# A change to a kernel

A Trainium2 kernel in Tile. Each change is traced through the code before it is run; then its result is given, and at the end why.

## The inputs

The reference program's inputs, by name, type and shape:

~~~text
x: float32 [4096, 512]
adj: int32 [4096, 4096]
L0_gnn_WQ: float32 [512, 512]
L0_gnn_WK: float32 [512, 512]
L0_gnn_WV: float32 [512, 512]
L0_gnn_we: float32 [1, 64]
L0_gnn_be: float32 [1]
L1_gnn_W_self: float32 [512, 512]
L1_gnn_b_self: float32 [512]
L1_gnn_W_nb: float32 [512, 512]
L1_gnn_b_nb: float32 [512]
L1_gnn_W_comb: float32 [1024, 512]
L1_gnn_b_comb: float32 [512]
~~~

## The kernel

This version passes the check below. Parts that the changes do not touch are left out, as marked.

~~~python
from contextlib import ExitStack
import concourse.bass as bass
import concourse.tile as tile
from concourse import mybir
from concourse.bass import ds, ts
from concourse.masks import make_identity
from concourse._compat import with_exitstack
F32 = mybir.dt.float32
BF16 = mybir.dt.bfloat16
I32 = mybir.dt.int32
AF = mybir.ActivationFunctionType
ALU = mybir.AluOpType
AX = mybir.AxisListType
PSUM = bass.MemoryType.PSUM
DRAM = bass.MemoryType.DRAM
P = 128
D = 512
NC = D // P
H = 8
HD = D // H
EPS = 1e-5
NEG = -1.0e30
FLOOR = -1.0e29
TIE = -(2.0**-25)
def layernorm(nc, pool, x, xn, n):
    st = pool.tile([P, n, 6], F32, tag="ln_st", name="ln_st")
    mv = pool.tile([P, n, 2], F32, tag="ln_mv", name="ln_mv")
# ... lines 28 to 30 left out
    v = pool.tile([P, n], F32, tag="ln_v", name="ln_v")
    nc.vector.tensor_scalar(v, mv[:, :, 1], EPS, None, ALU.add)
    s = pool.tile([P, n], F32, tag="ln_s", name="ln_s")
    nc.scalar.activation(s, v, AF.Sqrt)
    r = pool.tile([P, n], F32, tag="ln_r", name="ln_r")
    nc.vector.reciprocal(r, s)
    c = pool.tile([P, n], F32, tag="ln_c", name="ln_c")
# ... lines 38 to 45 left out
def split3(nc, pool, src, d1, d2, d3, shape):
    nc.scalar.copy(d1, src)
    r = pool.tile(shape, F32, tag="split_r", name="split_r")
    nc.vector.tensor_tensor(r, src, d1, ALU.subtract)
    nc.scalar.copy(d2, r)
    nc.vector.tensor_tensor(d3, r, d2, ALU.subtract)
# ... lines 52 to 69 left out
):
    nc = tc.nc
    N = x.shape[0]
    KT = N // P
    TB = 4
    NB = KT // TB
    CH = 512
    NCH = N // CH
    HALF = N // 2
    G8 = 8
    NG = KT // G8
    GPH = NG // 2
    QCH = 1024
    dram = ctx.enter_context(tc.tile_pool(name="dram", bufs=1, space=DRAM))
    qT_d = dram.tile([2, KT, P, 2, P], F32, tag="qT_d", name="qT_d")
    kT_d = dram.tile([2, P, N], F32, tag="kT_d", name="kT_d")
    vS_d = dram.tile([P, KT, 4, 3, HD], BF16, tag="vS_d", name="vS_d")
    mT_d = dram.tile([KT, P, KT, P], BF16, tag="mT_d", name="mT_d")
    x1_d = dram.tile([N, D], F32, tag="x1_d", name="x1_d")
    cpool = ctx.enter_context(tc.tile_pool(name="const", bufs=1))
    ident = cpool.tile([P, P], F32, tag="ident", name="ident")
    make_identity(nc, ident)
    identb = cpool.tile([P, P], BF16, tag="identb", name="identb")
    nc.vector.tensor_copy(identb, ident)
    deg = cpool.tile([P, KT, N // QCH], F32, tag="deg", name="deg")
    with ExitStack() as l0:
        rpool = l0.enter_context(tc.tile_pool(name="resident", bufs=1))
        kT = rpool.tile([P, 2, N], F32, tag="kT", name="kT")
        vS = rpool.tile([P, KT, 4, 3, HD], BF16, tag="vS", name="vS")
        e_all = rpool.tile([P, KT, H], F32, tag="e_all", name="e_all")
        with ExitStack() as pa:
            wp = pa.enter_context(tc.tile_pool(name="w", bufs=1))
            ap = pa.enter_context(tc.tile_pool(name="a", bufs=2))
            pst = pa.enter_context(tc.tile_pool(name="pst", bufs=2, space=PSUM))
            psm = pa.enter_context(tc.tile_pool(name="psm", bufs=4, space=PSUM))
            pse = pa.enter_context(tc.tile_pool(name="pse", bufs=1, space=PSUM))
            def load_x(b):
                xt = ap.tile([P, TB, D], F32, tag="xt", name="xt")
                nc.sync.dma_start(
                    xt, x[ds(b * TB * P, TB * P), :].rearrange("(t p) f -> p t f", p=P)
                )
                return xt
            nxt = load_x(0)
            ws = []
            for name, w in (("wq", wqT), ("wk", wkT), ("wv", wvT)):
                t = wp.tile([P, NC, D], F32, tag=name, name=name)
# ... lines 116 to 118 left out
            web = wp.tile([P, 2], F32, tag="web", name="web")
            nc.gpsimd.memset(web, 0.0)
            for j in range(2):
                nc.gpsimd.dma_start(
                    web[j * HD : (j + 1) * HD, j : j + 1], we.rearrange("o d -> d o")
                )
            beb = wp.tile([P, 1], F32, tag="beb", name="beb")
            nc.gpsimd.dma_start(beb, be.rearrange("(o d) -> o d", o=1).to_broadcast([P, 1]))
            for b in range(NB):
                xt = nxt
                if b + 1 < NB:
                    nxt = load_x(b + 1)
                xn = ap.tile([P, TB, D], F32, tag="xn", name="xn")
                layernorm(nc, ap, xt, xn, TB)
                hT = ap.tile([P, NC, TB * P], F32, tag="hT", name="hT")
                for t in range(TB):
                    pt = pst.tile([P, NC, P], F32, tag="pt", name="pt")
# ... lines 136 to 138 left out
                qst = ap.tile([P, NC, TB * P], F32, tag="qst", name="qst")
                kst = ap.tile([P, 2, TB * P], F32, tag="kst", name="kst")
                for w_s, isq in ((wq_s, True), (wk_s, False)):
                    for e in range(NC):
                        pm = psm.tile([P, TB * P], F32, tag="pm", name="pm")
# ... lines 144 to 165 left out
                vst = ap.tile([P, TB, 4, 3, HD], BF16, tag="vst", name="vst")
                for t in range(TB):
                    pm = psm.tile([P, H, HD], F32, tag="pm", name="pv")
# ... lines 169 to 176 left out
                    for g in range(2):
                        dst = vS[:, b * TB + t] if g == 0 else vst[:, t]
                        split3(
                            nc, ap, pm[:, 4 * g : 4 * g + 4, :],
                            dst[:, :, 0, :], dst[:, :, 1, :], dst[:, :, 2, :],
                            [P, 4, HD],
                        )
                    pe = pse.tile([P, H], F32, tag="pe", name="pe")
# ... lines 185 to 196 left out
        with ExitStack() as pb:
            bp = pb.enter_context(tc.tile_pool(name="b", bufs=2))
            b3 = pb.enter_context(tc.tile_pool(name="b3", bufs=3))
            ps_s = pb.enter_context(tc.tile_pool(name="ps_s", bufs=2, space=PSUM))
            ps_t = pb.enter_context(tc.tile_pool(name="ps_t", bufs=2, space=PSUM))
            ps_a = pb.enter_context(tc.tile_pool(name="ps_a", bufs=2, space=PSUM))
            def load_tile(g, qt):
                qT = bp.tile([P, 2, P], F32, tag="qT", name="qT")
                nc.sync.dma_start(qT, qT_d[g, qt])
                xg = bp.tile([P, 2 * P], F32, tag="xg", name="xg")
                nc.sync.dma_start(xg, x[ts(qt, P), ts(g, 2 * P)])
                am = bp.tile([P, N], BF16, tag="am", name="am")
                for j in range(N // QCH):
                    at = b3.tile([P, QCH], I32, tag="adj", name="adj")
# ... lines 211 to 215 left out
            def mask_out(qt, am):
                for j in range(N // QCH):
                    mk = bp.tile([P, QCH], BF16, tag="mk", name="mk")
                    nc.vector.tensor_scalar(
                        mk, am[:, ts(j, QCH)], -1.0, None, ALU.is_ge, ALU.add,
                        accum_out=deg[:, qt, j : j + 1],
                    )
                    pt = ps_t.tile([P, G8, P], BF16, tag="pt", name="ptm")
                    for i in range(G8):
                        nc.tensor.transpose(pt[:, i, :], mk[:, ts(i, P)], identb)
                    mT = bp.tile([P, G8, P], BF16, tag="mT", name="mT")
                    nc.scalar.copy(mT, pt)
                    nc.gpsimd.dma_start(mT_d[qt, :, ts(j, G8), :], mT)
            def compare(u, s, hf):
                S, m = u["S"][s], u["m"][s]
                hd = b3.tile([P, HALF], BF16, tag="hd", name="hd")
                nc.vector.tensor_scalar(
                    hd, S[:, ts(hf, HALF)], m[:, 1:2], TIE, ALU.subtract, ALU.is_ge
                )
                u["hd"][s, hf] = hd
            def scores(u, j):
                g, qt, pr = u["at"]
                for s in range(2):
                    pss = ps_s.tile([P, CH], F32, tag=f"ps{s}", name=f"ps{s}")
                    u["ps"][s] = pss
                    nc.tensor.matmul(
                        pss,
                        u["qT"][s * HD : (s + 1) * HD, pr, :],
                        kT[s * HD : (s + 1) * HD, pr, ts(j, CH)],
                        start=True,
                        stop=True,
                    )
                for s in range(2):
                    h = 4 * g + 2 * pr + s
                    nc.scalar.activation(
# ... lines 251 to 253 left out
                        bias=e_all[:, qt, h : h + 1],
                        scale=HD**-0.5,
                    )
            def rowmax(u, hf):
# ... lines 258 to 269 left out
            def transposed(u, k):
                s, gi = divmod(k, NG)
                hd = u["hd"][s, gi // GPH]
                pt = ps_t.tile([P, G8, P], BF16, tag="pt", name="pt")
# ... lines 274 to 277 left out
                hT = b3.tile([P, G8, P], BF16, tag="hdT", name="hdT")
# ... lines 279 to 283 left out
            def values(u, k, hT):
                g, qt, pr = u["at"]
                s, gi = divmod(k, NG)
                if gi == 0:
                    u["av"] = ps_a.tile([P, 3 * HD], F32, tag="av", name="av")
# ... lines 289 to 297 left out
                if gi == NG - 1:
                    nc.vector.tensor_reduce(
                        u["o"][:, ts(2 * pr + s, HD)],
                        u["av"].rearrange("p (t d) -> p d t", t=3),
                        AX.X,
                        ALU.add,
                    )
                    if pr == 1 and s == 1:
                        xo = bp.tile([P, 2 * P], F32, tag="xo", name="xo")
                        nc.vector.scalar_tensor_tensor(
                            xo, u["o"], 1.0 / H, u["xg"], ALU.mult, ALU.add
                        )
                        nc.gpsimd.dma_start(x1_d[ts(qt, P), ts(g, 2 * P)], xo)
            tiles = [(g, qt) for g in range(2) for qt in range(KT)]
            loaded = load_tile(*tiles[0])
            prev = None
            NK = 2 * NG
            for ti in range(len(tiles) + 1):
                for pr in range(2):
                    u = None
                    if ti < len(tiles):
                        g, qt = tiles[ti]
                        if pr == 0:
                            qT, xg, am = loaded
                            o = bp.tile([P, 2 * P], F32, tag="o", name="o")
                        if g == 1 and qt == 0:
                            nc.sync.dma_start(kT[:, pr, :], kT_d[pr])
                        u = {
                            "at": (g, qt, pr), "qT": qT, "xg": xg, "am": am, "o": o,
                            "S": [b3.tile([P, N], F32, tag="S", name="S") for _ in range(2)],
                            "m": [b3.tile([P, 2], F32, tag=f"m{s}", name=f"m{s}") for s in range(2)],
# ... lines 329 to 364 left out
    with ExitStack() as l1:
        rp = l1.enter_context(tc.tile_pool(name="l1res", bufs=1))
        rdeg = rp.tile([P, KT], F32, tag="rdeg", name="rdeg")
# ... lines 368 to 370 left out
        Gs = rp.tile([P, KT, 3, D], BF16, tag="Gs", name="Gs")
        R = rp.tile([P, KT, D], F32, tag="R", name="R")
        with ExitStack() as pf:
            fp = pf.enter_context(tc.tile_pool(name="fold", bufs=1))
            pst = pf.enter_context(tc.tile_pool(name="pst1", bufs=2, space=PSUM))
            psm = pf.enter_context(tc.tile_pool(name="psm1", bufs=4, space=PSUM))
            wS = fp.tile([P, NC, D], F32, tag="wS", name="wS")
            wN = fp.tile([P, NC, D], F32, tag="wN", name="wN")
            bb = fp.tile([P, D], F32, tag="bb", name="bb")
            nc.sync.dma_start(bb, bcomb.rearrange("(o d) -> o d", o=1).to_broadcast([P, D]))
            with tc.tile_pool(name="foldtmp", bufs=1) as ft:
                for k, (wT, bias, dst) in enumerate(((wselfT, bself, wS), (wnbT, bnb, wN))):
                    wt = ft.tile([P, NC, D], F32, tag="wt", name="wt")
                    nc.sync.dma_start(wt, wT.rearrange("(c p) f -> p c f", p=P))
                    wc = ft.tile([P, NC, D], F32, tag="wc", name="wc")
                    nc.sync.dma_start(wc, wcomb[ts(k, D), :].rearrange("(c p) f -> p c f", p=P))
                    bc = ft.tile([P, NC], F32, tag="bc", name="bc")
                    nc.sync.dma_start(bc, bias.rearrange("(c p) -> p c", p=P))
                    bw = ft.tile([P, NC, P], F32, tag="bw", name="bw")
                    for c in range(NC):
                        nc.vector.tensor_copy(bw[:, c, :], bc[:, c : c + 1].to_broadcast([P, P]))
                    for i in range(NC):
                        pm = psm.tile([P, D], F32, tag="pm", name="pmw")
# ... lines 394 to 399 left out
                    pm = psm.tile([P, D], F32, tag="pm", name="pmb")
# ... lines 401 to 405 left out
            fq = pf.enter_context(tc.tile_pool(name="f2", bufs=2))
            for qt in range(KT):
                xt = fq.tile([P, 1, D], F32, tag="xt", name="xt1")
                nc.sync.dma_start(xt[:, 0, :], x1_d[ts(qt, P), :])
                xn = fq.tile([P, 1, D], F32, tag="xn", name="xn1")
                layernorm(nc, fq, xt, xn, 1)
                pt = pst.tile([P, NC, P], F32, tag="pt", name="pt1")
                for c in range(NC):
                    nc.tensor.transpose(pt[:, c, :], xn[:, 0, ts(c, P)], ident)
                hT = fq.tile([P, NC, P], F32, tag="hT", name="hT1")
                nc.scalar.activation(hT, pt, AF.Relu)
                pg = psm.tile([P, D], F32, tag="pm", name="pg")
                pr_ = psm.tile([P, D], F32, tag="pm", name="pr")
# ... lines 419 to 425 left out
        with ExitStack() as pc:
            cp = pc.enter_context(tc.tile_pool(name="c", bufs=3))
            psc = pc.enter_context(tc.tile_pool(name="psc", bufs=2, space=PSUM))
            for qt in range(KT):
                mT = cp.tile([P, KT, P], BF16, tag="mT1", name="mT1")
                nc.sync.dma_start(mT, mT_d[qt])
                x1 = cp.tile([P, D], F32, tag="x1", name="x1")
                nc.sync.dma_start(x1, x1_d[ts(qt, P), :])
                pa_ = psc.tile([P, D], F32, tag="agg", name="agg")
# ... lines 435 to 440 left out
                y = cp.tile([P, D], F32, tag="y", name="y")
# ... lines 442 to 446 left out
SEG = 256
NPL = 4096 // SEG
LIST = 24
LEV = 4
BINS = 32
META = 64
M_PEN = LIST
M_DEG = 2 * LIST
M_LN = M_DEG + 1
M_RD = M_LN + 2
ROW = D + META
M_X = ROW
ROWX = ROW + D
CAPS = (24, 15, 14, 13, 12, 12, 12, 11, 11, 11, 10, 10, 10, 10, 9, 9,
        9, 9, 9, 8, 8, 8, 8, 8, 7, 7, 7, 7, 6, 6, 6, 5)
GRP = 4
GMAX = 10
DENSE = 8
MAGIC = 0x5F3759DF
def stats_of(nc, pool, x, mv):
    st = pool.tile([P, 6], F32, tag="st_s", name="st_s")
    nc.vector.bn_stats(st, x)
    nc.vector.bn_aggr(mv, st)
def newton(nc, pool, v, r, n, steps):
    c = pool.tile([P, n], F32, tag="nw_c", name="nw_c")
    for _ in range(steps):
        nc.vector.tensor_tensor(c, r, r, ALU.mult)
        nc.vector.tensor_tensor(c, c, v, ALU.mult)
        nc.vector.tensor_scalar(c, c, -0.5, 1.5, ALU.mult, ALU.add)
        nc.vector.tensor_tensor(r, r, c, ALU.mult)
# ... lines 477 to 479 left out
):
    nc = tc.nc
    N = x.shape[0]
    KT = N // P
    TB = 2
    NB = KT // TB
    dram = ctx.enter_context(tc.tile_pool(name="sdram", bufs=1, space=DRAM))
    K_d = dram.tile([N + P, ROWX], F32, tag="K_d", name="K_d")
    V_d = dram.tile([N * H, HD], F32, tag="V_d", name="V_d")
    G_d = dram.tile([N + P, D], F32, tag="G_d", name="G_d")
    W_d = dram.tile([N, SEG], F32, tag="W_d", name="W_d")
    X1_d = dram.tile([N, D], F32, tag="X1_d", name="X1_d")
    cp = ctx.enter_context(tc.tile_pool(name="sconst", bufs=1))
    ident = cp.tile([P, P], F32, tag="sid", name="sid")
    make_identity(nc, ident)
    identb = cp.tile([P, P], BF16, tag="sidb", name="sidb")
    beb = cp.tile([P, 1], F32, tag="sbe", name="sbe")
    hio = cp.tile([P, H], F32, tag="hio", name="hio")
    nc.gpsimd.iota(hio, [[1, H]], base=0, channel_multiplier=0, allow_small_or_imprecise_dtypes=True)
    ones = cp.tile([P, P], F32, tag="s1", name="s1")
    nc.vector.memset(ones, 1.0)
    flags = cp.tile([P, KT], F32, tag="flags", name="flags")
    nc.vector.memset(flags, 0.0)
    nfl = [0]
    def flag_col():
        nfl[0] += 1
        return flags[:, nfl[0] - 1 : nfl[0]]
    perm = cp.tile([P, KT], I32, tag="perm", name="perm")
    sidx = cp.tile([P, KT, LIST], I32, tag="sidx", name="sidx")
    smeta = cp.tile([P, KT, 8], F32, tag="smeta", name="smeta")
    cnts = cp.tile([P, KT], F32, tag="cnts", name="cnts")
    bb = cp.tile([P, D], F32, tag="sbb", name="sbb")
    wp = ctx.enter_context(tc.tile_pool(name="sw", bufs=1))
    EARLY_V = list(range(1, KT - 1, 2))
    late_v = [t for t in range(KT) if t not in EARLY_V]
    RING = 3
    room = wp.tile([P, KT * D], F32, tag="hT_R", name="hTall")
    def hT(t):
        k = RING + late_v0.index(t) if t in late_v0 else EARLY_V.index(t) % RING
        return room[:, ts(k, D)].rearrange("p (c q) -> p c q", q=P)
# ... lines 520 to 522 left out
    def load_w(name, w, tag):
        t = wp.tile([P, NC, D], F32, tag=tag, name=name)
        nc.sync.dma_start(t, w.rearrange("(c p) f -> p c f", p=P))
        ws[name] = t
    V_w = V_d.rearrange("(n h) d -> n (h d)", h=H)
    def project(dst, h, w):
        for c in range(NC):
            nc.tensor.matmul(dst, h[:, c, :], w[:, c, :], start=(c == 0), stop=(c == NC - 1))
    with ExitStack() as pa:
        pa.enter_context(tc.manual_schedule())
        lp = pa.enter_context(tc.tile_pool(name="sl", bufs=1))
        li = pa.enter_context(ExitStack())
        ap = li.enter_context(tc.tile_pool(name="sa", bufs=2))
        l3 = pa.enter_context(ExitStack())
        a3 = l3.enter_context(tc.tile_pool(name="sa3", bufs=4))
        pst = pa.enter_context(tc.tile_pool(name="spst", bufs=2, space=PSUM))
        psm = pa.enter_context(tc.tile_pool(name="spsm", bufs=4, space=PSUM))
        psw = pa.enter_context(tc.tile_pool(name="spsw", bufs=2, space=PSUM))
        XB = 4
        st = [dict() for _ in range(KT)]
        def load_x(t):
            xt = ap.tile([P, D], F32, tag="xt", name="xt", bufs=10)
            nc.sync.dma_start(xt, x[ts(t, P), :])
            st[t]["x"] = xt
        def load_adj(t):
            halves = []
            for j in range(2):
                k = (2 * t + j) % 7
                if k < 4:
                    at = a3.tile([P, N // 2], I32, tag="adjt", name="adjt")
                else:
                    at = spare[:, ts(k - 4, N // 2)].bitcast(I32)
                nc.sync.dma_start(at, adj[ts(t, P), ts(j, N // 2)])
                halves.append(at)
            st[t]["adj"] = halves
        def no_self(t):
            j, c = divmod(t * P, N // 2)
            blk = st[t]["adj"][j][:, c : c + P]
            st[t]["own"] = ap.tile([P, P], I32, tag="own", name="own", bufs=3)
            nc.gpsimd.affine_select(
                out=st[t]["own"], in_=blk, pattern=[[1, P]], compare_op=ALU.is_equal, fill=0,
                base=0, channel_multiplier=-1,
            )
            nc.gpsimd.affine_select(
                out=blk, in_=blk, pattern=[[1, P]], compare_op=ALU.not_equal, fill=0,
                base=0, channel_multiplier=-1,
            )
        web = lp.tile([P, HD], F32, tag="swe", name="swe")
        bcs = [cp.tile([P, NC], F32, tag=f"bc{k}", name="bc") for k in range(2)]
        for t in range(XB):
            load_x(t)
        nc.scalar.dma_start(web, we.to_broadcast([P, HD]))
        load_w("wk", wkT, "w_a")
        load_adj(0)
# ... lines 577 to 581 left out
        planes = lp.tile([P, NPL, P], BF16, tag="planes", name="planes")
        for s in range(NPL):
            nc.vector.tensor_scalar(planes[:, s, :], ident, float(2 ** (s + 8)), None, ALU.mult)
        meta = lp.tile([P, KT, META], F32, tag="meta", name="meta")
        nc.gpsimd.memset(meta, 0.0)
        jrow = lp.tile([P, SEG], BF16, tag="jrow", name="jrow")
        nc.gpsimd.iota(jrow, [[1, SEG]], base=0, channel_multiplier=0, allow_small_or_imprecise_dtypes=True)
        sgb = lp.tile([P, 1], F32, tag="sgb", name="sgb")
# ... lines 590 to 593 left out
        zero = lp.tile([P, D], F32, tag="s0", name="s0")
        nc.gpsimd.memset(zero, 0.0)
        top = lp.tile([P, KT, LIST], F32, tag="top", name="top")
        degs = lp.tile([P, KT, 2], F32, tag="degs", name="degs")
        selfs = lp.tile([P, KT], F32, tag="selfs", name="selfs")
        slot0 = lp.tile([P, KT], F32, tag="slot0", name="slot0")
        tri = lp.tile([P, P], BF16, tag="tri", name="tri")
        onesb = lp.tile([P, P], BF16, tag="onesb", name="onesb")
        binv = lp.tile([P, BINS, KT], F32, tag="binv", name="binv")
        pio = lp.tile([P, P], F32, tag="pio", name="pio")
        pcol = lp.tile([P, 1], F32, tag="pcol", name="pcol")
        def pads():
            for c in range(0, ROWX, D):
                w = min(D, ROWX - c)
                nc.gpsimd.dma_start(K_d[N : N + P, c : c + w], zero[:, 0:w])
            nc.gpsimd.dma_start(G_d[N : N + P, :], zero)
# ... lines 610 to 630 left out
        def masks(t, j):
            mk = ap.tile([P, N // 2], BF16, tag="mkt", name="mkt", bufs=4)
            nc.scalar.activation(
                mk, st[t]["adj"][j], AF.Sigmoid, bias=sgb, scale=400.0,
                accum_out=degs[:, t, j : j + 1],
            )
            st[t].setdefault("mk", []).append(mk)
        def of_self(t):
            junk = ap.tile([P, P], BF16, tag="junk", name="junk", bufs=1)
            nc.scalar.activation(
                junk, st[t]["own"], AF.Sigmoid, bias=sgb, scale=400.0,
                accum_out=selfs[:, t : t + 1],
            )
        def pack(t):
            pw = psw.tile([P, SEG], F32, tag="pw", name="pw")
            nc.tensor.matmul(pw, identb, jrow, start=True, stop=False)
            for s in range(NPL):
                j, i = divmod(s, NPL // 2)
                nc.tensor.matmul(
                    pw, planes[:, s, :], st[t]["mk"][j][:, ts(i, SEG)],
                    start=False, stop=(s == NPL - 1),
                )
            st[t]["pw"] = pw
        def stats(t):
            if t % XB == 0:
                mvs = ap.tile([P, XB, 2], F32, tag="mv", name="mv", bufs=3)
                for k in range(XB):
                    st[t + k]["mv"] = mvs
            stats_of(nc, ap, st[t]["x"], st[t]["mv"][:, t % XB, :])
        def deviations(t):
            mv = st[t]["mv"]
            v = ap.tile([P, XB], F32, tag="rs_v", name="rs_v")
            nc.vector.tensor_scalar(v, mv[:, :, 1], EPS, None, ALU.add)
            g = ap.tile([P, XB], I32, tag="rs_h", name="rs_h")
            nc.vector.tensor_scalar(g, v.bitcast(I32), 1, None, ALU.logical_shift_right)
            rs = meta[:, t : t + XB, M_LN]
            nc.vector.tensor_scalar(rs.bitcast(I32), g, -1.0, float(MAGIC), ALU.mult, ALU.add)
            newton(nc, ap, v, rs, XB, 3)
            nc.vector.scalar_tensor_tensor(
                meta[:, t : t + XB, M_LN + 1], mv[:, :, 0], -1.0, rs, ALU.mult, ALU.mult
            )
        def norm(t):
            hn = ap.tile([P, D], F32, tag="hn", name="hn")
            nc.scalar.activation(
                hn, st[t]["x"], AF.Relu, bias=meta[:, t, M_LN + 1 : M_LN + 2],
                scale=meta[:, t, M_LN : M_LN + 1],
            )
            st[t]["hn"] = hn
        def turned(t):
            pt = pst.tile([P, NC, P], F32, tag="pt", name="pt")
            for c in range(NC):
                nc.tensor.transpose(pt[:, c, :], st[t]["hn"][:, ts(c, P)], ident)
            st[t]["pt"] = pt
        def turned_copy(t):
            nc.scalar.copy(hT(t), st[t]["pt"])
        def keys(t):
            st[t]["pk"] = psm.tile([P, D], F32, tag="pm", name="pk")
            project(st[t]["pk"], hT(t), ws["wk"])
        def keys_out(t):
            ks = ap.tile([P, D], F32, tag="ks", name="ks")
            nc.vector.scalar_tensor_tensor(
                ks.rearrange("p (h d) -> p h d", h=H),
                st[t]["pk"].rearrange("p (h d) -> p h d", h=H), HD**-0.5,
                web.unsqueeze(1).to_broadcast([P, H, HD]), ALU.mult, ALU.add,
            )
            nc.gpsimd.dma_start(K_d[ts(t, P), 0:D], ks)
        def values(t, ps):
            pv = ps.tile([P, D], F32, tag="pm", name="pv")
            project(pv, hT(t), ws["wv"])
            return pv
        def values_out(t, pv, pool, eng):
            vs = pool.tile([P, D], F32, tag="gs", name="vs")
            nc.scalar.activation(vs, pv, AF.Copy, scale=1.0 / H)
            eng.dma_start(V_w[ts(t, P), :], vs)
        def words_out(t):
            ww = ap.tile([P, SEG], F32, tag="ww", name="ww")
            nc.scalar.copy(ww, st[t]["pw"])
            nc.gpsimd.dma_start(W_d[ts(t, P), :], ww)
        def top24(dst, src, w1, w2):
            nc.vector.max(dst[:, 0:8], src)
            nc.vector.match_replace(w1, dst[:, 0:8], src, 0.0)
            nc.vector.max(dst[:, 8:16], w1)
            nc.vector.match_replace(w2, dst[:, 8:16], w1, 0.0)
            nc.vector.max(dst[:, 16:24], w2)
        def words_top(t):
            w1 = ap.tile([P, SEG], F32, tag="w1", name="w1", bufs=1)
            w2 = ap.tile([P, SEG], F32, tag="w2", name="w2", bufs=1)
            top24(top[:, t, :], st[t]["pw"], w1, w2)
        BATCHES = (0, 8, 16, 24, 28, 30, KT)
        NBM = 8
        def decode(t0, n):
            W = n * LIST
            src = top[:, t0 : t0 + n, :].rearrange("p t l -> p (t l)")
            nc.vector.tensor_reduce(flag_col(), top[:, t0 : t0 + n, LIST - 1], AX.X, ALU.max)
            wi = lp.tile([P, NBM * LIST], I32, tag="d_wi", name="d_wi")[:, :W]
            nc.vector.tensor_copy(wi, src)
            ji = lp.tile([P, NBM * LIST], I32, tag="d_ji", name="d_ji")[:, :W]
            nc.vector.tensor_scalar(ji, wi, SEG - 1, None, ALU.bitwise_and)
            jf = lp.tile([P, NBM * LIST], F32, tag="d_jf", name="d_jf")[:, :W]
            nc.vector.tensor_scalar(jf, ji, float(1 - 127 * SEG), None, ALU.add)
            nc.vector.tensor_scalar(wi, wi, 8, None, ALU.logical_shift_right)
            wf = lp.tile([P, NBM * LIST], F32, tag="d_wf", name="d_wf")[:, :W]
            nc.vector.tensor_copy(wf, wi)
            cand = lp.tile([P, NBM, LEV, LIST], F32, tag="d_cand", name="d_cand")[:, :n]
            pb = lp.tile([P, NBM * LIST], I32, tag="d_pb", name="d_pb")[:, :W]
            yield
            for l in range(LEV):
                nc.vector.tensor_scalar(pb, wf.bitcast(I32), 0x7F800000, None, ALU.bitwise_and)
                nc.vector.scalar_tensor_tensor(
                    cand[:, :, l, :], pb.rearrange("p (t l) -> p t l", l=LIST),
                    float(SEG) / 2**23, jf.rearrange("p (t l) -> p t l", l=LIST),
                    ALU.mult, ALU.add,
                )
                nc.vector.tensor_tensor(wf, wf, pb.bitcast(F32), ALU.subtract)
                yield
            f = flag_col()
# ... lines 747 to 750 left out
            lf = lp.tile([P, NBM, LIST], F32, tag="d_lf", name="d_lf")[:, :n]
            w1 = lp.tile([P, LEV * LIST], F32, tag="d_w1", name="d_w1")
            w2 = lp.tile([P, LEV * LIST], F32, tag="d_w2", name="d_w2")
# ... lines 754 to 764 left out
            z = lp.tile([P, NBM, LIST], F32, tag="d_z", name="d_z")[:, :n]
# ... lines 766 to 780 left out
            pen = mt[:, :, M_PEN : M_PEN + LIST]
            nc.gpsimd.tensor_scalar(pen, mt[:, :, 0:LIST], float(N), NEG, ALU.is_ge, ALU.mult)
            nc.gpsimd.tensor_scalar(pen, pen, beb, None, ALU.add)
            nc.gpsimd.dma_start(
                K_d[ds(t0 * P, n * P), D:ROW].rearrange("(t p) f -> p t f", p=P), mt
            )
        def on(step, t, *args):
            if 0 <= t < KT:
                step(t, *args)
# ... lines 790 to 797 left out
        def decode_some(n):
            for _ in range(n):
                next(decoding, None)
        FROM_X = KT // 2
        for t in range(KT):
# ... lines 803 to 806 left out
            if t == 3:
                nc.scalar.dma_start(beb, be.rearrange("(o d) -> o d", o=1).to_broadcast([P, 1]))
            on(no_self, t + 1)
            on(masks, t, 0)
# ... lines 811 to 839 left out
        for b in range(4):
# ... lines 841 to 843 left out
            )
        nc.sync.dma_start(bb, bcomb.rearrange("(o d) -> o d", o=1).to_broadcast([P, D]))
        for b, bias in zip(bcs, (bself, bnb)):
            nc.sync.dma_start(b, bias.rearrange("(c p) -> p c", p=P))
        l3.close()
        fo = pa.enter_context(tc.tile_pool(name="sfo", bufs=3))
        def more_values(n):
            for t in late_v[:n]:
                values_out(t, values(t, psm), fo, nc.scalar)
            del late_v[:n]
        rk = pa.enter_context(tc.tile_pool(name="srk", bufs=1))
        one = rk.tile([P, BINS * KT], F32, tag="r_one", name="r_one")
        nc.gpsimd.memset(one, 1.0)
        degc = rk.tile([P, KT], F32, tag="degc", name="degc")
        nc.vector.tensor_tensor(degc, degs[:, :, 0], degs[:, :, 1], ALU.add)
        rank = rk.tile([P, KT], I32, tag="rank", name="rank")
        nc.vector.tensor_scalar(rank, degc, float(BINS - 1), None, ALU.min)
        nc.vector.tensor_copy(degc, rank)
        oh = rk.tile([P, BINS, KT], BF16, tag="r_oh", name="r_oh")
        nc.vector.tensor_tensor(
            oh, degc.unsqueeze(1).to_broadcast([P, BINS, KT]), binv, ALU.is_equal
        )
        tot = rk.tile([P, BINS * KT], F32, tag="r_tot", name="r_tot")
        acc = rk.tile([P, BINS * KT], F32, tag="r_acc", name="r_acc")
        ohf = oh.rearrange("p b t -> p (b t)")
        HF = BINS * KT // 2
        pts = [psm.tile([P, HF], F32, tag="pm", name="r_pt") for k in range(2)]
# ... lines 871 to 873 left out
        pps = [psm.tile([P, HF], F32, tag="pm", name="r_pp") for k in range(2)]
        for k in range(2):
            nc.tensor.matmul(pps[k], tri, ohf[:, ts(k, HF)], start=True, stop=True)
        words_out(KT - 2)
        pack(KT - 1)
        words_out(KT - 1)
        words_top(KT - 2)
        keys_out(KT - 1)
        nc.vector.memset(acc[:, 0:1], 0.0)
        nc.vector.tensor_tensor_scan(
            acc[:, 1:], one[:, 1:], tot[:, : BINS * KT - 1], 0.0, ALU.mult, ALU.add
        )
        for k in range(2):
            nc.vector.tensor_tensor(acc[:, ts(k, HF)], pps[k], acc[:, ts(k, HF)], ALU.add)
        more_values(4)
        nc.vector.tensor_tensor(acc, acc, ohf, ALU.mult)
        nc.vector.tensor_reduce(
            degc, acc.rearrange("p (b t) -> p t b", b=BINS), AX.X, ALU.add
        )
        nc.vector.tensor_copy(rank, degc)
        ri = rk.tile([P, 2, KT], I32, tag="r_i", name="r_i")
        nc.vector.tensor_scalar(ri[:, 0, :], rank, P - 1, None, ALU.bitwise_and)
        nc.vector.tensor_scalar(ri[:, 1, :], rank, 7, None, ALU.logical_shift_right)
        rf = rk.tile([P, 2, KT], F32, tag="r_f", name="r_f")
        nc.vector.tensor_copy(rf, ri)
        ohp = rk.tile([P, KT, P], BF16, tag="r_ohp", name="r_ohp")
        HK = 27
        for t in range(HK, KT):
            nc.gpsimd.tensor_scalar(ohp[:, t, :], pio, rf[:, 0, t : t + 1], None, ALU.is_equal)
        ohr = rk.tile([P, KT, KT], F32, tag="r_tot", name="r_ohr")
        nc.vector.tensor_tensor(
            ohr, rf[:, 1, :].unsqueeze(2).to_broadcast([P, KT, KT]),
            pio[:, 0:KT].unsqueeze(1).to_broadcast([P, KT, KT]), ALU.is_equal,
        )
        nc.vector.tensor_tensor(
            ohp[:, 0:HK, :], rf[:, 0, 0:HK].unsqueeze(2).to_broadcast([P, HK, P]),
            pio.unsqueeze(1).to_broadcast([P, HK, P]), ALU.is_equal,
        )
        tk = rk.tile([P, KT, 2, KT], BF16, tag="r_acc", name="r_tk")
        nc.scalar.activation(tk[:, :, 0, :], ohr, AF.Copy, scale=pcol)
        nc.vector.tensor_tensor(
            tk[:, :, 1, :], ohr, pio[:, 0:KT].unsqueeze(2).to_broadcast([P, KT, KT]), ALU.mult
        )
        pp = psm.tile([P, 2, KT], F32, tag="pm", name="r_pm")
        for t in range(KT):
            nc.tensor.matmul(
                pp, ohp[:, t, :], tk[:, t], start=(t == 0), stop=(t == KT - 1)
            )
        more_values(2)
        decode_some(99)
        words_top(KT - 1)
        decoding = decode(BATCHES[-2], KT - BATCHES[-2])
        decode_some(99)
        p0 = rk.tile([P, KT], F32, tag="r_p0", name="r_p0")
        nc.vector.tensor_copy(p0, pp[:, 0, :])
        nc.vector.scalar_tensor_tensor(perm, pp[:, 1, :], float(P), p0, ALU.mult, ALU.add)
    with ExitStack() as pb:
        gp = pb.enter_context(tc.tile_pool(name="sg", bufs=4))
        bp = pb.enter_context(tc.tile_pool(name="sb", bufs=2))
        xp = pb.enter_context(tc.tile_pool(name="sbx", bufs=8))
        psq = pb.enter_context(tc.tile_pool(name="spsq", bufs=2, space=PSUM))
        pst = pb.enter_context(tc.tile_pool(name="spst2", bufs=2, space=PSUM))
        psm = pb.enter_context(tc.tile_pool(name="spsm2", bufs=4, space=PSUM))
        pb.enter_context(tc.manual_schedule())
        def gather(dst, src, idx):
            last[0] = nc.gpsimd.indirect_dma_start(
                out=dst, out_offset=None, in_=src,
                in_offset=bass.IndirectOffsetOnAxis(ap=idx, axis=0),
            )
        def put_rows(dst, r, src):
            if puts and puts[-1] is last[0]:
                nc.gpsimd.memset(gap, 0.0)
            new = nc.gpsimd.indirect_dma_start(
                out=dst, out_offset=bass.IndirectOffsetOnAxis(ap=perm[:, r : r + 1], axis=0),
                in_=src, in_offset=None,
            )
            for old in puts:
                tc.declare_no_dep(new.ins, old.ins, reason="disjoint rows")
            puts.append(new)
            last[0] = new
        puts, last = [], [None]
        gap = cp.tile([P, 1], F32, tag="gap", name="gap")
        def transposed(src):
            pt = pst.tile([P, NC, P], F32, tag="tr", name="tr")
            for c in range(NC):
                nc.tensor.transpose(pt[:, c, :], src[:, ts(c, P)], ident)
            return pt
        st = [dict() for _ in range(KT)]
        def rows(r):
            km = xp.tile([P, ROWX], F32, tag="km", name="km", bufs=8)
            gather(km, K_d[:, :], perm[:, r : r + 1])
            st[r].update(km=km, xg=km[:, M_X:ROWX])
        def lists(r):
            nc.vector.tensor_copy(sidx[:, r, :], st[r]["km"][:, D : D + LIST])
        def query_norm(r):
            s = st[r]
            nc.scalar.copy(smeta[:, r, :], s["km"][:, D + M_DEG : D + M_DEG + 8])
            s["hq"] = bp.tile([P, D], F32, tag="hn", name="hq")
            nc.scalar.activation(
                s["hq"], s["xg"], AF.Relu, bias=smeta[:, r, M_LN + 1 - M_DEG : M_LN + 2 - M_DEG],
                scale=smeta[:, r, M_LN - M_DEG : M_LN + 1 - M_DEG],
            )
        def query_turn(r):
            st[r]["hqp"] = transposed(st[r]["hq"])
        def query_copy(r):
            s = st[r]
            s["hqT"] = bp.tile([P, NC, P], F32, tag="hqT", name="hqT")
            nc.scalar.copy(s["hqT"], s["hqp"])
        def query(r):
            s = st[r]
            s["q"] = psq.tile([P, D], F32, tag="q", name="q")
            project(s["q"], s["hqT"], ws["wq"])
        def key_gathers(r):
            S = CAPS[r]
            tiles = [(st[r]["km"][:, 0:D].unsqueeze(1), 0, 1)]
            todo = []
            for g0 in range(1, S, GRP):
                g = min(GRP, S - g0)
                kg = gp.tile([P, GRP, D], F32, tag="kg", name="kg")
                for i in range(g):
                    todo.append((kg[:, i, :], K_d[:, :], sidx[:, r, g0 + i : g0 + i + 1]))
                tiles.append((kg[:, :g, :], g0, g))
            st[r]["kg"] = tiles
            return todo
        def value_gathers(r):
            s = st[r]
            s["o"] = xp.tile([P, D], F32, tag="o", name="o", bufs=2)
            return [(s["o"][:, ts(h, HD)], V_d[:, :], s["vi"][:, h : h + 1]) for h in range(H)]
        def scores(r):
            s = st[r]
            sc = bp.tile([P, LIST, H], F32, tag="sc", name="sc")
            for kk, g0, g in s["kg"]:
                pr = bp.tile([P, GRP, D], F32, tag="pr", name="pr", bufs=1)
                nc.vector.tensor_tensor(
                    pr[:, :g, :], s["q"].unsqueeze(1).to_broadcast([P, g, D]), kk, ALU.mult
                )
                nc.vector.tensor_reduce(
                    sc[:, g0 : g0 + g, :],
                    pr[:, :g, :].rearrange("p g (h d) -> p g h d", h=H), AX.X, ALU.add,
                )
            s["sc"] = sc
        def winners(r):
            s = st[r]
            S = CAPS[r]
            sc = s["sc"]
            idf = s["km"][:, D : D + LIST]
            pen = s["km"][:, D + M_PEN : D + M_PEN + LIST]
            nc.vector.tensor_tensor(
                sc[:, :S, :], sc[:, :S, :], pen[:, :S].unsqueeze(2).to_broadcast([P, S, H]),
                ALU.add,
            )
            m = bp.tile([P, H], F32, tag="m", name="m")
            nc.vector.tensor_reduce(
                m, sc[:, :S, :].rearrange("p s h -> p h s"), AX.X, ALU.max
            )
            nc.vector.tensor_tensor(
                sc[:, :S, :], sc[:, :S, :], m.unsqueeze(1).to_broadcast([P, S, H]), ALU.subtract
            )
            scf = sc[:, :S, :].rearrange("p s h -> p (s h)")
            nc.vector.tensor_scalar(scf, scf, TIE, None, ALU.is_ge)
            nc.vector.tensor_reduce(cnts[:, r : r + 1], scf, AX.X, ALU.add)
            nc.vector.tensor_tensor(
                sc[:, :S, :], sc[:, :S, :], idf[:, :S].unsqueeze(2).to_broadcast([P, S, H]),
                ALU.mult,
            )
            win = bp.tile([P, H], F32, tag="win", name="win")
            nc.vector.tensor_reduce(
                win, sc[:, :S, :].rearrange("p s h -> p h s"), AX.X, ALU.add
            )
            nc.vector.tensor_scalar(win, win, float(N - 1), float(H), ALU.min, ALU.mult)
            vi = xp.tile([P, H], I32, tag="vi", name="vi")
            nc.vector.tensor_tensor(vi, win, hio, ALU.add)
            s["vi"] = vi
        def layer1_stats(r):
            s = st[r]
            xo = xp.tile([P, D], F32, tag="xo", name="xo", bufs=2)
            nc.vector.tensor_tensor(xo, s["xg"], s["o"], ALU.add)
            nc.sync.dma_start(X1_d[ts(r, P), :], xo)
            mv = bp.tile([P, 2], F32, tag="mv1", name="mv1")
            stats_of(nc, bp, xo, mv)
            v = bp.tile([P, 1], F32, tag="v1", name="v1")
            nc.vector.tensor_scalar(v, mv[:, 1:2], EPS, None, ALU.add)
            rs = bp.tile([P, 1], F32, tag="rs1", name="rs1")
            nc.scalar.activation(rs, v, AF.Sqrt)
            s.update(xo=xo, mv=mv, v=v, rs=rs)
        def layer1_norm(r):
            s = st[r]
            xo, mv, v, rs = (s[k] for k in ("xo", "mv", "v", "rs"))
            nc.vector.reciprocal(rs, rs)
            newton(nc, bp, v, rs, 1, 1)
            nb = bp.tile([P, 1], F32, tag="nb1", name="nb1")
            nc.vector.scalar_tensor_tensor(nb, mv[:, 0:1], -1.0, rs, ALU.mult, ALU.mult)
            hn = bp.tile([P, D], F32, tag="hn1", name="hn1")
            nc.scalar.activation(hn, xo, AF.Relu, bias=nb, scale=rs)
            s["hn"] = hn
        def layer1_turn(r):
            st[r]["hnp"] = transposed(st[r]["hn"])
        def layer1_copy(r):
            s = st[r]
            s["hT1"] = bp.tile([P, NC, P], F32, tag="hT1", name="hT1")
            nc.scalar.copy(s["hT1"], s["hnp"])
        def layer1(r):
            s = st[r]
            for k, w in (("pg", wN), ("pr", wS)):
                s[k] = psm.tile([P, D], F32, tag="pm", name=k)
                project(s[k], s["hT1"], w)
        def layer1_move(r):
            s = st[r]
            s["gs"] = bp.tile([P, D], F32, tag="gs", name="gs")
            nc.scalar.copy(s["gs"], s["pg"])
        def layer1_out(r):
            s = st[r]
            own = bp.tile([P, D], F32, tag="own", name="own", bufs=1)
            nc.vector.scalar_tensor_tensor(
                own, s["pg"], smeta[:, r, M_RD + 1 - M_DEG : M_RD + 2 - M_DEG], bb,
                ALU.mult, ALU.add,
            )
            nc.vector.tensor_tensor(R[:, r, :], s["pr"], own, ALU.add)
        def scatter(r):
            put_rows(G_d[:, :], r, st[r]["gs"])
            st[r] = None
        F = None
        def load_fold():
            F = wp.tile([P, 4 * NC + 2, D], F32, tag="hT_R", name="sF")
            for k, wT in enumerate((wselfT, wnbT)):
                nc.sync.dma_start(
                    F[:, ds(2 * k * NC, NC), :], wT.rearrange("(c p) f -> p c f", p=P)
                )
                nc.sync.dma_start(
                    F[:, ds((2 * k + 1) * NC, NC), :],
                    wcomb[ts(k, D), :].rearrange("(c p) f -> p c f", p=P),
                )
                for c in range(NC):
                    nc.vector.tensor_copy(
                        F[:, 4 * NC + k, ts(c, P)], bcs[k][:, c : c + 1].to_broadcast([P, P])
                    )
            return F
        folded = [None, None]
        def fold(k):
            folded[k] = []
            wc = F[:, ds((2 * k + 1) * NC, NC), :]
            for i in range(NC):
                pm = psm.tile([P, D], F32, tag="pm", name="pmw")
                project(pm, F[:, ds(2 * k * NC, NC), ts(i, P)], wc)
                folded[k].append(pm)
        def fold_copy(k):
            for i, pm in enumerate(folded[k]):
                nc.scalar.copy((wS, wN)[k][:, i, :], pm)
            folded[k] = psm.tile([P, D], F32, tag="pm", name="pmb")
            project(
                folded[k], F[:, 4 * NC + k, :].rearrange("p (c q) -> p c q", q=P),
                F[:, ds((2 * k + 1) * NC, NC), :],
            )
        def fold_bias(k):
            nc.vector.tensor_tensor(bb, folded[k], bb, ALU.add)
# ... lines 1129 to 1132 left out
        def dense_words():
            wg = bp.tile([P, DENSE, SEG], F32, tag="pr", name="wg", bufs=1)
            for r in range(DENSE):
                gather(wg[:, r, :], W_d[:, :], perm[:, r : r + 1])
            return wg
        def dense_turn(wg):
            wT = wp.tile([P, 2, DENSE, P], I32, tag="w_a", name="wT")
            for a in range(0, DENSE, 2):
                pt = pst.tile([P, NC, P], F32, tag="tr", name="tr")
                for h in range(2):
                    for b in range(2):
                        nc.tensor.transpose(pt[:, 2 * h + b, :], wg[:, a + b, ts(h, P)], ident)
                nc.vector.tensor_copy(
                    wT[:, :, a : a + 2, :], pt.rearrange("p (h b) q -> p h b q", h=2)
                )
            return wT
        def on(step, r):
            if 0 <= r < KT:
                return step(r)
            return []
        LAST = {
# ... lines 1154 to 1164 left out
        def late(step, kind, i, lag):
            out_ = []
            for r in range(KT):
                if LAST[kind].get(r, r + lag) == i:
                    out_ += step(r) or []
            return out_
        for i in range(-5, KT + 5):
            if i == 1:
                F = load_fold()
            if i == 3:
                wS = wp.tile([P, NC, D], F32, tag="w_b", name="swS")
                wN = bp.tile([P, NC, D], F32, tag="swN", name="swN", bufs=1)
            if i == 7:
                R = wp.tile([P, KT, D], F32, tag="hT_R", name="sR")
            if i == KT:
                late(layer1_stats, "stats", i, 3)
            a, b = on(key_gathers, i), late(value_gathers, "value", i, 2)
            while a or b:
                for q, n in ((a, max(1, round(len(a) / max(1, len(b))))), (b, 1)):
                    for g in q[:n]:
                        gather(*g)
                    del q[:n]
            on(rows, i + 5)
            on(query_copy, i + 2)
            late(layer1_copy, "copy", i, 5)
            late(layer1_move, "move", i, 7)
            if i >= KT:
                late(layer1_out, "move", i, 7)
            if i != KT:
                late(layer1_stats, "stats", i, 3)
            on(query_norm, i + 4)
            on(query, i + 1)
            late(layer1, "layer1", i, 6)
            if i == KT + 3:
                wT = dense_turn(wg)
            if i in (-1, 0):
                n = 5 if i < 0 else KT
                for t in late_v[:n]:
                    values_out(t, values(t, psm), bp, nc.sync)
                del late_v[:n]
            for step, k in between.get(i, ()):
                step(k)
            on(scores, i)
            if i < KT:
                late(layer1_out, "move", i, 7)
            late(scatter, "move", i, 7)
            if i == KT + 1:
                wg = dense_words()
            on(winners, i)
            late(layer1_norm, "stats", i, 3)
            on(query_turn, i + 3)
            late(layer1_turn, "turn", i, 4)
            on(lists, i + 4)
    fl = ExitStack()
    fp = fl.enter_context(tc.tile_pool(name="sfl", bufs=1))
    over = fp.tile([P, KT], F32, tag="over", name="over")
    r = 0
    while r < KT:
        e = r
        while e < KT and CAPS[e] == CAPS[r]:
            e += 1
        nc.vector.tensor_scalar(
            over[:, r:e], smeta[:, r:e, 0], float(CAPS[r] - 1), 256.0, ALU.is_gt, ALU.mult
        )
        r = e
    nc.vector.tensor_scalar(cnts, cnts, float(H), 256.0, ALU.not_equal, ALU.mult)
    nc.vector.tensor_tensor(over, over, cnts, ALU.max)
    nc.vector.tensor_tensor(over, over, flags, ALU.max)
    with tc.tile_pool(name="spsf", bufs=1, space=PSUM) as psf:
        fm = fp.tile([P, 1], F32, tag="fm", name="fm")
        nc.vector.tensor_reduce(fm, over, AX.X, ALU.max)
        nc.vector.tensor_scalar(fm, fm, 256.0, None, ALU.is_ge)
        fps = psf.tile([1, 1], F32, tag="fp", name="fp")
        nc.tensor.matmul(fps, fm, ones[:, 0:1], start=True, stop=True)
        fi = cp.tile([1, 1], I32, tag="fi", name="fi")
        nc.vector.tensor_copy(fi, fps)
    fl.close()
    with ExitStack() as pd:
        dp = pd.enter_context(tc.tile_pool(name="sd", bufs=4))
        gp = pd.enter_context(tc.tile_pool(name="sdg", bufs=3))
        psd = pd.enter_context(tc.tile_pool(name="spsd", bufs=1, space=PSUM))
        order = pd.enter_context(ExitStack())
        order.enter_context(tc.manual_schedule())
        dacc = [psd.tile([P, D], F32, tag=f"da{r}", name="da") for r in range(DENSE)]
        masks, keys = {}, {}
        def dense_mask(s):
            mk = gp.tile([P, 2, DENSE, P], F32, tag="mk", name="mk")
            nc.vector.tensor_scalar(
                mk.rearrange("p h b q -> p (h b q)").bitcast(I32),
                wT.rearrange("p h b q -> p (h b q)"), 22 - s, 0x40000000,
                ALU.logical_shift_left, ALU.bitwise_and,
            )
            masks[s] = mk
        def dense_keys(s):
            gk = gp.tile([P, 2, D], F32, tag="gk", name="gk")
            nc.scalar.dma_start(
                gk, G_d[ds(s * SEG, SEG), :].rearrange("(h p) f -> p h f", p=P)
            )
            keys[s] = gk
        def dense_sum(s):
            todo = [(h, r) for h in range(2) for r in range(DENSE)]
            if s == NPL - 1:
                todo.sort(key=lambda hr: hr[1])
            for h, r in todo:
                nc.tensor.matmul(
                    dacc[r], masks[s][:, h, r, :], keys[s][:, h, :],
                    start=(s == 0 and h == 0), stop=(s == NPL - 1 and h == 1),
                )
        def load_x1(r):
            x1 = dp.tile([P, D], F32, tag="x1", name="x1", bufs=9)
            nc.sync.dma_start(x1, X1_d[ts(r, P), :])
            return x1
        def finish(r, acc, by, x1):
            y = R[:, r, :]
            nc.vector.scalar_tensor_tensor(y, acc, by, y, ALU.mult, ALU.add)
            nc.vector.scalar_tensor_tensor(y, y, 0.0, x1, ALU.max, ALU.add)
            done.append((r, y))
        def put():
            put_rows(out[:, :], *done.pop(0))
        def total(g, n):
            acc = dp.tile([P, D], F32, tag="acc", name="acc", bufs=2)
            nc.vector.tensor_reduce(
                acc, g[:, 0:n, :].rearrange("p n f -> p f n"), AX.X, ALU.add
            )
            return acc
        def halved(g, n):
            while n > 1:
                h = n // 2
                nc.vector.tensor_tensor(
                    g[:, 0:h, :], g[:, 0:h, :], g[:, n - h : n, :], ALU.add
                )
                n -= h
            return g[:, 0, :]
        half = cp.tile([P, DENSE], F32, tag="half", name="half")
# ... lines 1299 to 1311 left out
        for r in range(DENSE, KT):
# ... lines 1313 to 1316 left out
            gg = gp.tile([P, GMAX, D], F32, tag="gg", name="gg", bufs=3)
# ... lines 1318 to 1335 left out
def kernel_body(tc, *args):
    left = sparse_path(tc, *args)
    with tc.If(left > 0):
        general_path(tc, *args)
def program(arrays):
    import concourse.bacc as _bacc
    nc = _bacc.Bacc("TRN2", target_bir_lowering=False, num_devices=1)
    args = [
        nc.dram_tensor(n, a.shape, mybir.dt.from_np(a.dtype), kind="ExternalInput").ap()
        for n, a in arrays.items()
    ]
    args.append(
        nc.dram_tensor("out_dram", arrays["x_dram"].shape, F32, kind="ExternalOutput").ap()
    )
    with tile.TileContext(nc) as tc:
        kernel_body(tc, *args)
    return nc
def layout(inputs):
    import numpy as np
    names = [
        ("x", False), ("adj", False), ("L0_gnn_WQ", True), ("L0_gnn_WK", True),
        ("L0_gnn_WV", True), ("L0_gnn_we", False), ("L0_gnn_be", False),
        ("L1_gnn_W_self", True), ("L1_gnn_b_self", False), ("L1_gnn_W_nb", True),
        ("L1_gnn_b_nb", False), ("L1_gnn_W_comb", False), ("L1_gnn_b_comb", False),
    ]
    return {
        f"{n}_dram": np.ascontiguousarray(np.asarray(inputs[n]).T if t else np.asarray(inputs[n]))
        for n, t in names
    }
def kernel(**inputs):
    from concourse.bass_utils import run_bass_kernel_spmd as _run
    arrays = layout(inputs)
    r = _run(program(arrays), [arrays], core_ids=[0])
    return r.results[0]["out_dram"]
~~~

## The check

Each version is built for the chip and then run in the instruction-level simulator with its race detector on. The run must end, and the outputs must be finite and agree with the reference within bounds. A version can fail by a data race, a semaphore race, a deadlock, NaN or inf, wrong values, a read of memory that it has not written, or a refusal by the build. The simulator fills memory that was never written with NaN and refuses most reads of bytes that still belong to an earlier tile. Tile gives a tile its slot at its first write; tiles of one tag take their slots in the order in which the code first writes them, while other ready work may be reordered; a deadlock over slots is found when the kernel is built.

## Change 1, to the kernel above

~~~diff
--- before.py
+++ after.py
@@ -931,7 +931,7 @@
         gp = pb.enter_context(tc.tile_pool(name="sg", bufs=4))
         bp = pb.enter_context(tc.tile_pool(name="sb", bufs=2))
         xp = pb.enter_context(tc.tile_pool(name="sbx", bufs=8))
-        psq = pb.enter_context(tc.tile_pool(name="spsq", bufs=2, space=PSUM))
+        psq = pb.enter_context(tc.tile_pool(name="spsq", bufs=1, space=PSUM))
         pst = pb.enter_context(tc.tile_pool(name="spst2", bufs=2, space=PSUM))
         psm = pb.enter_context(tc.tile_pool(name="spsm2", bufs=4, space=PSUM))
         pb.enter_context(tc.manual_schedule())
@@ -1048,6 +1048,9 @@
             s = st[r]
             xo = xp.tile([P, D], F32, tag="xo", name="xo", bufs=2)
             nc.vector.tensor_tensor(xo, s["xg"], s["o"], ALU.add)
+            pm_ = psq.tile([P, D], F32, tag="pmk", name="pmk", bufs=1)
+            nc.vector.tensor_scalar(pm_[:, 0:8], s["sc"][:, 0, :], TIE, None, ALU.is_ge)
+            nc.vector.copy_predicated(xo.rearrange("p (h d) -> p h d", h=H), pm_[:, 0:8].bitcast(I32).unsqueeze(2).to_broadcast([P, H, HD]), s["o"].rearrange("p (h d) -> p h d", h=H))
             nc.sync.dma_start(X1_d[ts(r, P), :], xo)
             mv = bp.tile([P, 2], F32, tag="mv1", name="mv1")
             stats_of(nc, bp, xo, mv)
~~~

### Trace

1. The diff, hunk by hunk.
   - Hunk 1: pool `spsq` goes from `bufs=2` to `bufs=1`. Its tag `q` ([P, D] F32) now has one slot.
   - Hunk 2, in `layer1_stats`, adds three things. The first is tile `pm_`, tag `pmk`, `bufs=1`, [P, 512] F32 in `psq`. The second is a Vector `tensor_scalar` from `s["sc"][:, 0, :]` into `pm_[:, 0:8]`. The third is a Vector `copy_predicated` into `xo` with that mask and data `s["o"]`.

2. PSUM space. A [P, 512] F32 tile is 2048 bytes, one bank. `q` takes 1, `pmk` 1, `tr` 2 and `pm` 4, which makes 8 banks. The Trainium skill's PSUM page gives 8 banks of 2 KiB per partition, so the pools fit exactly.

3. Operands. The first new instruction reads SBUF and writes PSUM as F32, a 4-byte dtype, so the PSUM write rule is met. The second has one PSUM input (the mask); `o` and `xo` are in SBUF, and the mask is [P, 8] broadcast to [P, 8, 64]. `HD` is 64 and `H` is 8, so the shapes agree. Nothing printed makes either operand illegal.

4. Who writes `s["sc"]`? `scores(r)` creates it with `sc = bp.tile([P, LIST, H], F32, tag="sc", name="sc")` and stores it with `s["sc"] = sc`. `winners(r)` rewrites it. Before the change its last reader was the reduce into `win`, in `winners(r)`, iteration i = r. The name is still in `st[r]` when `layer1_stats(r)` runs, since `scatter` clears the entry later. The name resolves, but is the slot still held?

5. Slots of `sc`. `bp` is opened with `bufs=2` and the `sc` tile has no override, so there are two slots. The new last reader is in `late(layer1_stats, "stats", i, 3)`, which runs at i = r + 3 by the default `LAST[kind].get(r, r + lag)`. The `LAST` table is left out; the default is what the printed lines show. First trips:
   - i = 0: `scores(0)` takes slot 0.
   - i = 1: `scores(1)` takes slot 1.
   - i = 2: `scores(2)` first writes its `sc` by `tensor_reduce` and needs slot 0, held by row 0.
   - i = 3: `layer1_stats(0)` reads row 0's `sc`.

   Row 0's tile is released only after all its accessors, the one at i = 3 included. So the Vector reduce at i = 2 waits for a Vector instruction issued after it. Both sit on the same engine, whose queue the skill describes as strict FIFO, and the block is under `tc.manual_schedule()`, so the later read is not to be counted on to move ahead.

6. Could the read legally precede that write? `layer1_stats(0)` needs `s["o"]`, from `value_gathers(0)` at i = 2. Those gathers need only `vi` from `winners(0)`, so data alone would allow it, but the code's order puts the read after `scores(2)` and `winners(2)`. A middle trip is the same: row 10's `sc` is wanted by row 12 at i = 12 and read at i = 13. The last full reuse is row 31 over row 29, at i = 31, with row 29's default read at 32. The cycle repeats along the loop and starts at row 0.

7. The single `q` slot. At iteration i, `on(query, i + 1)` comes before `on(scores, i)`. TensorE's first write of row i+1's `q` then waits for Vector's `scores(i)`, which needs `q(i)` from the previous iteration. That alone is a lost overlap, provided no Vector instruction before `scores(i)` needs TensorE work behind `query(i + 1)`. Steps in `between`, such as `fold_bias`, sit exactly there, but their table is left out, so this second possible cycle stays open.

8. Values, had the kernel run. After `winners`, `sc` is a 0 or 1 mask times the index `idf`, taken here as non-negative. Compared with `TIE` = -2^-25 by `is_ge`, every element gives 1.0, whose bits are non-zero. `copy_predicated` would then overwrite all of `xo` with `o`, dropping `xg` from layer 1's input. That is a finite wrong result, reachable only if the slots resolved.

9. `pmk` itself. Its write and read are adjacent in `layer1_stats` on Vector, and the next row's write follows them. One slot suffices.

10. Weighing. The slot cycle on `sc` is met first, at i = 2, and is found when the kernel is built. The overwritten `xo` lies behind it. The forecast is a deadlock over the two slots of `sc`, with wrong values as the fault hidden behind it.

Verdict before the run: it deadlocks (chance of passing: 3 in 100).

### Result

The version deadlocked.

~~~text
DeadlockException: Deadlock detected!
Tile kg_3537 (needed by I-3543, InstDMACopy from kernel.py::939) is waiting for a slot of tag 'kg' (without tag= or offset=, a tile's tag is its name) of pool 'sg' (bufs=4); all of that tag's slots are held by kg_3399, kg_3400, kg_3401, kg_3402.
Tile q_3476 (needed by I-3477, InstMatmult from kernel.py::530) is waiting for a slot of tag 'q' (without tag= or offset=, a tile's tag is its name) of pool 'spsq' (bufs=1); all of that tag's slots are held by q_3360.
Tile sc_3501 (needed by I-3504, InstTensorReduce from kernel.py::1010) is waiting for a slot of tag 'sc' (without tag= or offset=, a tile's tag is its name) of pool 'sb' (bufs=2); all of that tag's slots are held by sc_3252, sc_3365.
If the tiles on a line above must be live at the same time, raise bufs= for their tag or give some of them another tag.
  line 1371, in kernel: r = _run(program(arrays), [arrays], core_ids=[0])
  line 1353, in program: with tile.TileContext(nc) as tc:
~~~

## Trying a fix

Step 5 holds: `sc_3501`, row 2's, waits at line 1010 while `sc_3252` and `sc_3365` hold both slots; the `q` and `kg` waits follow from it. A repair must save slot 0's differences before `sc` is rewritten and, by step 8, keep `xg` in `xo`.

~~~diff
--- before.py
+++ after.py
@@ -1030,4 +1030,6 @@
                 sc[:, :S, :], sc[:, :S, :], m.unsqueeze(1).to_broadcast([P, S, H]), ALU.subtract
             )
+            s["d0"] = xp.tile([P, H], F32, tag="d0", name="d0")
+            nc.vector.tensor_copy(s["d0"], sc[:, 0, :])
             scf = sc[:, :S, :].rearrange("p s h -> p (s h)")
             nc.vector.tensor_scalar(scf, scf, TIE, None, ALU.is_ge)
@@ -1048,8 +1050,9 @@
             s = st[r]
             xo = xp.tile([P, D], F32, tag="xo", name="xo", bufs=2)
-            nc.vector.tensor_tensor(xo, s["xg"], s["o"], ALU.add)
+            nc.vector.tensor_copy(xo, s["o"])
             pm_ = psq.tile([P, D], F32, tag="pmk", name="pmk", bufs=1)
-            nc.vector.tensor_scalar(pm_[:, 0:8], s["sc"][:, 0, :], TIE, None, ALU.is_ge)
+            nc.vector.tensor_scalar(pm_[:, 0:8], s["d0"], TIE, None, ALU.is_ge)
             nc.vector.copy_predicated(xo.rearrange("p (h d) -> p h d", h=H), pm_[:, 0:8].bitcast(I32).unsqueeze(2).to_broadcast([P, H, HD]), s["o"].rearrange("p (h d) -> p h d", h=H))
+            nc.vector.tensor_tensor(xo, s["xg"], xo, ALU.add)
             nc.sync.dma_start(X1_d[ts(r, P), :], xo)
             mv = bp.tile([P, 2], F32, tag="mv1", name="mv1")
~~~

The last read of `sc` returns to `winners(r)`, so two slots suffice. `d0` has the eight slots of `xp`, 256 bytes of data per partition, and its last read is in `layer1_stats`, where `km` is read too. With `xo` seeded from `o`, any mask leaves `o`, and `xg` is added afterwards. Open risks are SBUF room, the handling of the PSUM mask, and the single `q` slot beside the left-out `between` table; they look smaller than the fault removed. Chance of passing: 80 in 100.

The patched version passed the check.

The run confirms that `sc` was the blocker and that one `q` slot suffices in this order; it was not run on a chip. The patch cures the fault. "A repair must save slot 0's differences" is too strong: by the printed default lag a third `sc` slot would also break the cycle. What is given up is the predicated copy's effect: it writes `o` over `o`. No run tested the `xo` hunks alone.

## Why change 1 failed

The message gives half of the rule: a tile waits while all of its tag's slots are held. The other half is that a slot is held until all the tile's accessors are done. Before the change the last reader of `sc` was the reduce into `win`, in the iteration that wrote the tile, so two slots were enough under `tc.manual_schedule()`. The change put a read of row 0's tile behind row 2's first write, which needs the slot that this tile holds.

The second fault, found by reading in step 8, has its own rule: a predicated copy replaces its target wherever the mask is non-zero, so a sum that must survive there has to be formed after the copy or be in the data that it copies.

On a chip. The build stops while the instructions are being ordered, so no program exists and nothing reaches a chip.

The trace in hindsight. Step 5 decided it, with the default lag because `LAST` is left out. Step 7 left open whether one `q` slot could close a cycle of its own; the patched version keeps `bufs=1` for `spsq` and passes, so in this order it does not. The trace did not foresee the `kg` wait, which went away with the `sc` cycle. Step 8's second fault was never run by itself. The patched version avoids it by seeding `xo` from `o` and adding `xg` after the copy, which does not depend on the assumed non-negative `idf`.

To carry over. When a change adds a later read of a rotating tile in a manually ordered loop, count how many tiles of that tag are first written between the tile's own write and the new read, and compare that with `bufs`. If the count reaches `bufs`, as rows 1 and 2 do here, and none of those tiles is released before the read, a write ahead of the read needs the slot that the read still holds.
